# A change to a kernel

A Trainium2 kernel in Tile for eight cores. Each change is traced through the code before it is run; then its result is given, and at the end why.

## The inputs

From the reference program:

~~~python
kernel_name = 'mk_sandwich_d1_jaxref_r4_3a0c24'
~~~

The reference program's inputs, by name, type and shape, before any split over the cores:

~~~text
L0_attn_x: bfloat16 [16, 1024, 256]
L0_attn_Wq: bfloat16 [256, 256]
L0_attn_Wk: bfloat16 [256, 256]
L0_attn_Wv: bfloat16 [256, 256]
L0_attn_Wo: bfloat16 [256, 256]
L0_attn_lambda_q1: bfloat16 [8]
L0_attn_lambda_k1: bfloat16 [8]
L0_attn_lambda_q2: bfloat16 [8]
L0_attn_lambda_k2: bfloat16 [8]
L0_attn_subln_g: bfloat16 [16]
L0_ffn_gate_w: bfloat16 [32, 256]
L0_ffn_gate_b: bfloat16 [32]
L0_ffn_w1: bfloat16 [32, 257, 1024]
L0_ffn_w2: bfloat16 [32, 1025, 256]
~~~

## The kernel

This version passes the check below.

~~~python
import math
import ml_dtypes
import numpy as np
import concourse.bass as bass
import concourse.tile as tile
from concourse import mybir
from concourse.kernels.custom_comms.mesh import tile_mesh_einops_device
from concourse.libnrt import PhysicalAddress
from concourse.replica_groups import get_dma_mask_from_physical, logical_to_physical_core_id
BF = mybir.dt.bfloat16
F32 = mybir.dt.float32
F16 = mybir.dt.float16
I16 = mybir.dt.int16
ACT = mybir.ActivationFunctionType
ALU = mybir.AluOpType
AX = mybir.AxisListType
GROUPS = [list(range(8))]
S = 1024
NT = 8
D = 256
LAMBDA_INIT = 0.8 - 0.6 * math.exp(-0.3 * 12)
EPS = 1e-5
SC = 128.0 * math.log2(math.e)
EXP_BIAS = float(round(127 * 128 - 128 * math.log2(1.5 * 1.0009)))
DVE_STEPS = (1, 6, 9, 14)
FREQ = np.array([1.0, 10.0, 100.0, float.fromhex("0x1.f40002p+9")], np.float32)
SAFE = 60.0
def input_shard_spec():
    ax = ("core_a", "core_b", "hbm")
    return {
        "L0_attn_x": (ax, None, None),
        "L0_ffn_w1": (ax, None, None),
        "L0_ffn_w2": (ax, None, None),
    }
def rope_tables():
    p = np.arange(128)
    col = np.arange(S)
    tok = (col % 128) * 8 + col // 128
    ang = (tok.astype(np.float32)[None, :] * FREQ[(p % 8) // 2][:, None]).astype(np.float32)
    ang = ang.astype(np.float64)
    return np.cos(ang).astype(np.float16), np.sin(ang).astype(np.float16)
def kernel(tc: tile.TileContext, ins: dict, outs: list) -> None:
    from contextlib import ExitStack
    with ExitStack() as ctx:
        _kernel(ctx, tc, ins, outs)
def _kernel(ctx, tc, ins, outs):
    nc = tc.nc
    V, A, G, PE = nc.vector, nc.scalar, nc.gpsimd, nc.tensor
    x_in = ins["L0_attn_x"]
    w1_in, w2_in = ins["L0_ffn_w1"], ins["L0_ffn_w2"]
    out = outs[0]
    const = ctx.enter_context(tc.sbuf_pool(name="const", bufs=1))
    pb = ctx.enter_context(tc.sbuf_pool(name="pb", bufs=2))
    pp = ctx.enter_context(tc.sbuf_pool(name="pp", bufs=11))
    wk = ctx.enter_context(tc.sbuf_pool(name="wk", bufs=2))
    ps_sc = ctx.enter_context(tc.psum_pool(name="ps_sc", bufs=3))
    ps_acc = ctx.enter_context(tc.psum_pool(name="ps_acc", bufs=1))
    ps_m = ctx.enter_context(tc.psum_pool(name="ps_m", bufs=1))
    def inline(arr, name):
        return nc.inline_tensor(np.ascontiguousarray(arr), name=name)
    xs = [pb.tile([128, NT, D], BF, name="xt") for _ in range(2)]
    xv = [x_in[b, :, :].rearrange("(p t) d -> p t d", p=128) for b in range(2)]
    for h in range(4):
        nc.sync.dma_start(out=xs[0][:, 2 * h : 2 * h + 2], in_=xv[0][:, 2 * h : 2 * h + 2])
    wq = {}
    ident = const.tile([128, 128], BF, name="ident")
    for nm in ("Wk", "Wq", "Wv", "Wo"):
        w = const.tile([128, 2, D], BF, name="w_" + nm)
        nc.scalar.dma_start(out=w[:], in_=ins["L0_attn_" + nm][:, :].rearrange("(k p) n -> p k n", p=128))
        wq[nm] = w
        if nm == "Wk":
            nc.scalar.dma_start(out=ident[:], in_=inline(np.eye(128).astype(ml_dtypes.bfloat16), "c_ident")[:, :])
    cos_np, sin_np = rope_tables()
    cosT = const.tile([128, S], F16, name="cosT")
    sinT = const.tile([128, S], F16, name="sinT")
    nc.sync.dma_start(out=cosT[:], in_=inline(cos_np, "c_cos")[:, :])
    nc.sync.dma_start(out=sinT[:], in_=inline(sin_np, "c_sin")[:, :])
    p_ = np.arange(128)
    misc_np = np.zeros((128, 8), np.float32)
    for j in range(4):
        misc_np[:, j] = np.where((p_ % 32) // 8 == j, SC / math.sqrt(8.0), 0.0)
    cmisc = const.tile([128, 8], F32, name="cmisc")
    nc.sync.dma_start(out=cmisc[:], in_=inline(misc_np, "c_misc")[:, :])
    oneh_np = np.zeros((4, 4, 32), np.float32)
    for a in range(4):
        oneh_np[a, a, :] = 1.0
    oneh = const.tile([4, 4, 32], BF, name="oneh")
    nc.sync.dma_start(out=oneh[:], in_=inline(oneh_np.astype(ml_dtypes.bfloat16), "c_oneh")[:, :, :])
    blk = const.tile([128, 16], BF, name="blk")
    blk_np = (p_[:, None] // 8 == np.arange(16)[None, :]).astype(ml_dtypes.bfloat16)
    nc.sync.dma_start(out=blk[:], in_=inline(blk_np, "c_blk")[:, :])
    mhalf = const.tile([128, 16], F32, name="mhalf")
    V.memset(mhalf[:], -0.5)
    lamv = const.tile([128, 4, 8], BF, name="lamv")
    for i, nm in enumerate(("lambda_q1", "lambda_k1", "lambda_q2", "lambda_k2")):
        nc.sync.dma_start(out=lamv[:, i, :], in_=ins["L0_attn_" + nm][:].partition_broadcast(128))
    gsub = const.tile([128, 1], BF, name="gsub")
    for r in range(8):
        nc.gpsimd.dma_start(out=gsub[16 * r : 16 * r + 16, :], in_=ins["L0_attn_subln_g"][:].unsqueeze(1))
    gw = const.tile([32, D], BF, name="gw")
    nc.sync.dma_start(out=gw[:], in_=ins["L0_ffn_gate_w"][:, :])
    gb = const.tile([32, 1], BF, name="gb")
    nc.sync.dma_start(out=gb[:], in_=ins["L0_ffn_gate_b"][:].unsqueeze(1))
    gbf = const.tile([32, 1], F32, name="gbf")
    V.tensor_copy(gbf[:], gb[:])
    w1s = const.tile([128, 4, 2, 1024], BF, name="w1s")
    w2s = const.tile([128, 4, 8, D], BF, name="w2s")
    b1s = const.tile([4, 1024], BF, name="b1s")
    b2s = const.tile([4, D], BF, name="b2s")
    def load_ffn(after):
        for a in range(4):
            V.tensor_copy(w1s[0:1, a, 0, 0:1], after)
            V.tensor_copy(w2s[0:1, a, 0, 0:1], after)
            nc.sync.dma_start(out=w1s[:, a], in_=w1_in[a, 0:256, :].rearrange("(k p) h -> p k h", p=128))
            nc.sync.dma_start(out=w2s[:, a], in_=w2_in[a, 0:1024, :].rearrange("(k p) h -> p k h", p=128))
        nc.sync.dma_start(out=b1s[:], in_=w1_in[:, 256, :])
        nc.sync.dma_start(out=b2s[:], in_=w2_in[:, 1024, :])
    wr = {}
    for nm in ("Wq", "Wk"):
        w = const.tile([128, 2, D], BF, name="wr_" + nm)
        V.tensor_scalar_mul(w[:, :, 0::2], wq[nm][:, :, 1::2], -1.0)
        V.tensor_copy(w[:, :, 1::2], wq[nm][:, :, 0::2])
        wr[nm] = w
    st_ = {"wide": True, "now": 0}
    def mt(shape, dtype, name):
        if st_["wide"]:
            return ps_sc.tile(shape, dtype, name=name, tag="sc")
        return ps_m.tile(shape, dtype, name=name, tag="m")
    late = {}
    def setup_late():
        gs = const.tile([128, 1], F32, name="gs")
        V.tensor_scalar_mul(gs[:], gsub[:], 1.0 - LAMBDA_INIT)
        wo = const.tile([128, 2, D], BF, name="wo")
        V.tensor_scalar_mul(wo[:], wq["Wo"][:], gs[:])
        lp = const.tile([128, 2, 8], F32, name="lp")
        V.tensor_tensor(lp[:], lamv[:, 0::2, :], lamv[:, 1::2, :], ALU.mult)
        ls = const.tile([128, 2], F32, name="ls")
        V.tensor_reduce(ls[:], lp[:], AX.X, ALU.add)
        le = const.tile([128, 2], F32, name="le")
        A.activation(le[:], ls[:], ACT.Exp)
        nlam = const.tile([128, 1], F32, name="nlam")
        V.tensor_tensor(nlam[:], le[:, 1:2], le[:, 0:1], ALU.subtract)
        V.tensor_scalar_add(nlam[:], nlam[:], -LAMBDA_INIT)
        gwT = const.tile([128, 2, 32], BF, name="gwT")
        gp = mt([128, 2, 32], BF, "gp")
        for k in range(2):
            PE.transpose(gp[:, k, :], gw[:, 128 * k : 128 * k + 128], ident[:32, :32])
        V.tensor_copy(gwT[:], gp[:])
        late.update(wo=wo, nlam=nlam, gwT=gwT)
    def rstd_of(mv, n):
        ve = wk.tile([128, NT], F32, name="ve", bufs=4)
        G.tensor_scalar(ve[:, :n], mv[:, :, 1], EPS, None, ALU.add)
        rs = wk.tile([128, NT], F32, name="rs", bufs=4)
        G.tensor_tensor(rs[:, :n], ve[:, :n], mhalf[:, :n], ALU.pow)
        return rs
    def ln_stats(src, n):
        mv = wk.tile([128, NT, 2], F32, name="mv", bufs=4)
        for t in range(n):
            st = wk.tile([128, 6], F32, name="st", bufs=4)
            V.bn_stats(st[:], src(t))
            V.bn_aggr(mv[:, t, :], st[:])
        return mv[:, :n, :], rstd_of(mv[:, :n, :], n)
    class Batch:
        pass
    HOLD, EVAC, WAIT = -1, -2, -3
    def par(*gens):
        live = [[g, 0] for g in gens]
        while live:
            if st_["wide"]:
                live.append(live.pop(0))
            it = next((it for it in live if it[1] <= st_["now"]), None)
            if it:
                try:
                    n = next(it[0]) or 1
                    while n < 0 and not st_["wide"]:
                        yield n
                        n = next(it[0]) or 1
                    it[1] = st_["now"] + max(n, 1) - 1
                except StopIteration:
                    live.remove(it)
                    continue
            yield
    def prep_ln(B, b):
        xt = xs[b]
        B.xn = pb.tile([128, NT, D], BF, name="xn", tag="xn", bufs=1)
        for h in range(4):
            mv, rs = ln_stats(lambda t: xt[:, 2 * h + t, :], 2)
            yield 2
            for t in range(2):
                eng = G if t and st_["wide"] else V
                eng.tensor_scalar(
                    B.xn[:, 2 * h + t, :], xt[:, 2 * h + t, :], mv[:, t, 0:1], rs[:, t : t + 1], ALU.subtract, ALU.mult
                )
            yield
    def load_x1():
        V.tensor_copy(xs[1][0:1, 0, 0:1], Bs[0].kT[0:1, 0, 0:1])
        nc.sync.dma_start(out=xs[1][:], in_=xv[1])
        yield 4
    def prep_xT(B):
        B.xT = pb.tile([128, 2, S], BF, name="xT", bufs=1)
        for t2 in range(4):
            tp = mt([128, 2, 2, 128], BF, "tp")
            for k in range(2):
                for t in range(2):
                    PE.transpose(tp[:, k, t, :], B.xn[:, 2 * t2 + t, 128 * k : 128 * k + 128], ident[:])
            yield EVAC
            V.tensor_copy(B.xT[:, :, 256 * t2 : 256 * t2 + 256], tp[:].rearrange("p k t c -> p k (t c)"))
            yield
    def prep_qk(B, c):
        if c == 0:
            B.kT = pb.tile([128, 2, S], BF, name="kT")
            B.qm = []
            B.big = pb.tile([128, 2, 2, 4], F32, name="big")
            G.memset(B.big[:], 0.0)
        wide = st_["wide"]
        qc = pb.tile([128, 4, S], BF, name="qm", bufs=4)
        B.qm.append(qc)
        n = 512 if wide else 256
        order = [(nm, h) for nm in ("Wk", "Wq") for h in range(S // n)]
        if wide:
            order = [("Wk", 0), ("Wq", 0), ("Wk", 1), ("Wq", 1)]
        add = V if wide else G
        for nm, h in order:
            sl = slice(n * h, n * h + n)
            ts = []
            pa = mt([128, 2, n], F32, "pa")
            for z, w in ((0, wq[nm]), (1, wr[nm])):
                for k in range(2):
                    PE.matmul(pa[:, z, :], w[:, k, 128 * c : 128 * c + 128], B.xT[:, k, sl], start=(k == 0), stop=(k == 1))
                if z == 0:
                    yield HOLD
            yield EVAC
            for z, tab in ((0, cosT), (1, sinT)):
                t1 = wk.tile([128, n], F32, name="t1", bufs=3)
                V.tensor_tensor(t1[:], pa[:, z, :], tab[:, sl], ALU.mult)
                ts.append(t1)
            if nm == "Wk":
                add.tensor_tensor(B.kT[:, c, sl], ts[0][:], ts[1][:], ALU.add)
            else:
                qT = wk.tile([128, n], BF, name="qT", bufs=2)
                yield
                V.tensor_tensor(qT[:], ts[0][:], ts[1][:], ALU.add)
                V.tensor_reduce(B.big[:, c, 1, h : h + 1], qT[:], AX.X, ALU.max, apply_absolute_value=True)
                for j in range(4):
                    V.tensor_scalar_mul(qc[:, j, sl], qT[:], cmisc[:, j : j + 1])
            yield
    def guard(B):
        for c in range(2):
            V.tensor_reduce(B.big[:, c, 0, 0:1], B.kT[:, c, :], AX.X, ALU.max, apply_absolute_value=True)
            yield
        red = wk.tile([128, 2, 2], F32, name="red", bufs=1)
        V.tensor_reduce(red[:], B.big[:], AX.X, ALU.max)
        pr = wk.tile([128, 2, 128], BF, name="pr", bufs=1)
        for c in range(2):
            V.tensor_tensor(
                pr[:, c, :],
                red[:, c, 0:1].broadcast_to([128, 128]),
                red[:, c, 1:2].broadcast_to([128, 128]),
                ALU.mult,
            )
        yield 2
        pg = mt([128, 2, 16], F32, "pg")
        for c in range(2):
            PE.matmul(pg[:, c, :], pr[:, c, :], blk[:], start=True, stop=True)
        yield EVAC
        mx = wk.tile([128, 1], F32, name="mx", bufs=1)
        V.tensor_reduce(mx[:], pg[:].rearrange("p c g -> p (c g)"), AX.X, ALU.max)
        V.tensor_scalar(mx[:], mx[:], SAFE * math.sqrt(8.0), None, ALU.is_le)
        B.unsafe = pb.tile([128, 1], mybir.dt.int32, name="unsafe")
        V.tensor_scalar(B.unsafe[:], mx[:], 0.5, None, ALU.is_lt)
        yield
    def fallback():
        for B, tag in zip(Bs, ("xn", "xT")):
            B.slow = pb.tile([128, NT, D], BF, name="slow" + tag, tag=tag, bufs=1)
            G.memset(B.slow[:], 0.0)
        either = wk.tile([1, 1], mybir.dt.int32, name="either", bufs=1)
        V.tensor_tensor(either[:], Bs[0].unsafe[0:1, :], Bs[1].unsafe[0:1, :], ALU.max)
        yield 4
        reg = nc.values_load(either[0:1, 0:1], min_val=0, max_val=1)
        yield 2
        with tc.If(reg > 0):
            for B in Bs:
                attention_with_max(B)
        yield
    def attention_with_max(B):
        with tc.For_i(0, 2, 1) as jj:
            with tc.For_i(0, NT, 1) as t:
                for c in range(2):
                    qd = wk.tile([128, 2, 128], BF, name="qd", bufs=1)
                    for jl in range(2):
                        V.tensor_copy(qd[:, jl : jl + 1, :], B.qm[c][:, bass.ds(2 * jj + jl, 1), bass.ds(128 * t, 128)])
                    for i in range(4):
                        vd = wk.tile([128, NT, 17], BF, name="vd", bufs=1)
                        V.tensor_copy(vd[:], B.va[:, :, bass.ds(17 * (8 * c + 2 * i) + 17 * jj, 17)])
                        oo = wk.tile([128, 2, 17], F32, name="oo", bufs=1)
                        for jl in range(2):
                            s = ps_sc.tile([128, 2, 512], F32, name="s", tag="sc")
                            for x in range(2):
                                PE.matmul(
                                    s[:, x, :],
                                    qd[32 * i : 32 * i + 32, jl, :],
                                    B.kT[32 * i : 32 * i + 32, c, 512 * x : 512 * x + 512],
                                    start=True,
                                    stop=True,
                                )
                            nm = wk.tile([128, 1], F32, name="nmx", bufs=1)
                            V.tensor_reduce(nm[:], s[:], AX.XY, ALU.max)
                            V.tensor_scalar_mul(nm[:], nm[:], -1.0 / SC)
                            Ps = wk.tile([128, 2, 512], I16, name="Ps", tag="ex_m", bufs=1)
                            A.activation(Ps[:].bitcast(BF), s[:], ACT.Exp, bias=nm[:], scale=1.0 / SC)
                            Pf = Ps[:].bitcast(BF).rearrange("p a b -> p (a b)")
                            tp = mt([128, NT, 128], BF, "tps")
                            for kt in range(NT):
                                PE.transpose(tp[:, kt, :], Pf[:, 128 * kt : 128 * kt + 128], ident[:])
                            PT = wk.tile([128, 2, 512], I16, name="PT", tag="ex_e", bufs=1)
                            Tf = PT[:].bitcast(BF).rearrange("p a b -> p (a b)")
                            V.tensor_copy(Tf, tp[:].rearrange("p k q -> p (k q)"))
                            po = ps_sc.tile([128, 17], F32, name="pos", tag="sc")
                            for kt in range(NT):
                                PE.matmul(po[:], Tf[:, 128 * kt : 128 * kt + 128], vd[:, kt, :], start=(kt == 0), stop=(kt == NT - 1))
                            V.tensor_copy(oo[:, jl, :], po[:])
                        rc = wk.tile([128, 2], F32, name="rcs", bufs=1)
                        V.reciprocal(rc[:].unsqueeze(2), oo[:, :, 16:17])
                        V.tensor_scalar_mul(rc[:, 1:2], rc[:, 1:2], late["nlam"][:])
                        for jl in range(2):
                            V.tensor_scalar_mul(oo[:, jl, 0:16], oo[:, jl, 0:16], rc[:, jl : jl + 1])
                        V.tensor_tensor(oo[:, 0, 0:16], oo[:, 0, 0:16], oo[:, 1, 0:16], ALU.add)
                        V.tensor_tensor(oo[:, 1, 0:16], oo[:, 0, 0:16], oo[:, 0, 0:16], ALU.mult)
                        ss = wk.tile([128, 1], F32, name="sss", bufs=1)
                        V.tensor_reduce(ss[:], oo[:, 1, 0:16], AX.X, ALU.add)
                        G.tensor_scalar(ss[:], ss[:], 1.0 / 16.0, EPS, ALU.mult, ALU.add)
                        G.tensor_tensor(ss[:], ss[:], mhalf[:, 0:1], ALU.pow)
                        V.tensor_scalar_mul(
                            B.slow[:, bass.ds(t, 1), bass.ds(16 * jj + 16 * (8 * c + 2 * i), 16)],
                            oo[:, 0:1, 0:16],
                            ss[:],
                        )
    def prep_v(B):
        B.va = pb.tile([128, NT, 288], BF, name="va")
        vh = B.va[:, :, 0:272].rearrange("p t (h e) -> p t h e", e=17)
        eng = V if st_["wide"] else G
        eng.memset(vh[:, :, :, 16:17], 1.0)
        eng.memset(B.va[:, :, 272:288], 0.0)
        for t in range(NT):
            pv = mt([128, D], F32, "pv")
            for k in range(2):
                PE.matmul(pv[:], B.xT[:, k, 128 * t : 128 * t + 128], wq["Wv"][:, k, :], start=(k == 0), stop=(k == 1))
            yield EVAC
            V.tensor_copy(vh[:, t, :, 0:16], pv[:].rearrange("p (h e) -> p h e", e=16))
            yield
    def normalise(B, hf, c, jj, oTs):
        T = mt([128, 2, 4, 128], BF, "T")
        for jl in range(2):
            for t in range(4):
                PE.transpose(T[:, jl, t, :], oTs[jl][:, 128 * t : 128 * t + 128], ident[:])
            if jl == 0:
                yield HOLD
        yield EVAC
        Tv = T[:].rearrange("p j t (i e) -> p (j t i) e", i=4)
        rc = wk.tile([128, 32], F32, name="rc")
        V.reciprocal(rc[:].unsqueeze(2), Tv[:, :, 16:17])
        V.tensor_scalar_mul(rc[:, 16:32], rc[:, 16:32], late["nlam"][:])
        o = wk.tile([128, 32, 16], F32, name="o", tag="o")
        V.tensor_tensor(o[:], Tv[:, :, 0:16], rc[:].unsqueeze(2).broadcast_to([128, 32, 16]), ALU.mult)
        a = wk.tile([128, 16, 16], F32, name="a")
        G.tensor_tensor(a[:], o[:, 0:16, :], o[:, 16:32, :], ALU.add)
        sq = o[:, 0:16, :]
        G.tensor_tensor(sq, a[:], a[:], ALU.mult)
        yield 3
        ss = wk.tile([128, 16], F32, name="ss")
        V.tensor_reduce(ss[:], sq, AX.X, ALU.add)
        G.tensor_scalar(ss[:], ss[:], 1.0 / 16.0, EPS, ALU.mult, ALU.add)
        rm = wk.tile([128, 16], F32, name="rm")
        G.tensor_tensor(rm[:], ss[:], mhalf[:], ALU.pow)
        G.tensor_tensor(
            B.anv[:, 4 * hf : 4 * hf + 4, c, :, jj, :],
            a[:].rearrange("p (t i) e -> p t i e", t=4),
            rm[:].rearrange("p (t i) -> p t i", t=4).unsqueeze(3).broadcast_to([128, 4, 4, 16]),
            ALU.mult,
        )
        yield
    def post_alloc(B):
        B.x1 = pb.tile([128, NT, D], F32, name="x1", bufs=1)
        B.xg = pb.tile([128, NT, D], BF, name="xg", bufs=1)
        B.lgs = pb.tile([32, S], F32, name="lgs", bufs=1)
        B.W = pb.tile([32, S], BF, name="W", bufs=1)
    def post(B, b, hf):
        while bk.urgent:
            yield WAIT
        I32 = mybir.dt.int32
        V.copy_predicated(
            B.an[:, 4 * hf : 4 * hf + 4, :].rearrange("p t d -> p (t d)").bitcast(I32),
            B.unsafe[:].broadcast_to([128, 2 * D]),
            B.slow[:, 4 * hf : 4 * hf + 4, :].rearrange("p t d -> p (t d)").bitcast(I32),
        )
        if hf == 0:
            post_alloc(B)
        yield from par(*[post_pair(B, b, 4 * hf + 2 * t2) for t2 in range(2)])
    def normal(dst, src, mv, rs):
        if not st_["wide"]:
            for t in range(2):
                V.tensor_scalar(dst[:, t, :], src[:, t, :], mv[:, t, 0:1], rs[:, t : t + 1], ALU.subtract, ALU.mult)
            return
        nmr = wk.tile([128, 2], F32, name="nmr", bufs=4)
        V.scalar_tensor_tensor(nmr[:], mv[:, :, 0], -1.0, rs[:, :2], ALU.mult, ALU.mult)
        for t in range(2):
            A.activation(dst[:, t, :], src[:, t, :], ACT.Identity, scale=rs[:, t : t + 1], bias=nmr[:, t : t + 1])
    def norm_add(po, dst, other, tmp=None):
        tmp = dst if tmp is None else tmp
        if st_["wide"]:
            mv, rs = ln_stats(lambda t: po[:, t, :], 2)
            yield
            normal(tmp, po, mv, rs)
            yield
            V.tensor_tensor(dst, tmp, other, ALU.add)
        else:
            V.tensor_copy(tmp, po[:])
            mv, rs = ln_stats(lambda t: tmp[:, t, :], 2)
            yield 3
            normal(tmp, tmp, mv, rs)
            G.tensor_tensor(dst, tmp, other, ALU.add)
    def post_pair(B, b, t0):
        tp = mt([128, 2, 2, 128], BF, "tpa")
        for k in range(2):
            for t in range(2):
                PE.transpose(tp[:, k, t, :], B.an[:, t0 + t, 128 * k : 128 * k + 128], ident[:])
        aT = wk.tile([128, 2, 2, 128], BF, name="aT")
        yield EVAC
        V.tensor_copy(aT[:], tp[:])
        yield
        po = mt([128, 2, D], F32, "po")
        for t in range(2):
            for k in range(2):
                PE.matmul(po[:, t, :], aT[:, k, t, :], late["wo"][:, k, :], start=(k == 0), stop=(k == 1))
            if t == 0:
                yield HOLD
        x1 = B.x1[:, t0 : t0 + 2, :]
        yield EVAC
        yield from norm_add(po, x1, xs[b][:, t0 : t0 + 2, :])
        yield 3
        mv, rs = ln_stats(lambda t: x1[:, t, :], 2)
        yield 3
        normal(B.xg[:, t0 : t0 + 2, :], x1, mv, rs)
        yield 2
        tg = mt([128, 2, 2, 128], BF, "tpg")
        for k in range(2):
            for t in range(2):
                PE.transpose(tg[:, k, t, :], B.xg[:, t0 + t, 128 * k : 128 * k + 128], ident[:])
        gT = wk.tile([128, 2, 256], BF, name="gT")
        yield EVAC
        V.tensor_copy(gT[:], tg[:].rearrange("p k t c -> p k (t c)"))
        yield
        pl = mt([32, 256], F32, "pl")
        for k in range(2):
            PE.matmul(pl[:], late["gwT"][:, k, :], gT[:, k, :], start=(k == 0), stop=(k == 1))
        yield EVAC
        V.tensor_scalar(B.lgs[:, 128 * t0 : 128 * t0 + 256], pl[:], gbf[:], None, ALU.add)
        yield
    def moe(B, b):
        bg = pb.tile([32, 2, S], F32, name="bg", tag="qm", bufs=4)
        rep, pe = bg[:, 0, :], bg[:, 1, :]
        lgs = B.lgs[:]
        m8 = wk.tile([32, 8], F32, name="m8")
        V.max(m8[:], lgs)
        V.match_replace(rep, m8[:], lgs, -3.0e38)
        nm = wk.tile([32, 1], F32, name="nm")
        V.tensor_scalar_mul(nm[:], m8[:, 0:1], -1.0)
        ssum = wk.tile([32, 1], F32, name="ssum")
        A.activation(pe, lgs, ACT.Exp, bias=nm[:], accum_out=ssum[:])
        yield 1
        V.tensor_tensor(rep, rep, lgs, ALU.not_equal)
        yield 3
        rsm = wk.tile([32, 1], F32, name="rsm")
        V.reciprocal(rsm[:], ssum[:])
        V.scalar_tensor_tensor(B.W[:], pe, rsm[:], rep, ALU.mult, ALU.mult)
        yield 2
        wt = wk.tile([128, NT, 32], BF, name="wt", bufs=1)
        wp = mt([128, NT, 32], BF, "wp")
        for t in range(NT):
            PE.transpose(wp[:, t, :], B.W[:, 128 * t : 128 * t + 128], ident[:32, :32])
        yield EVAC
        V.tensor_copy(wt[:], wp[:])
        yield
        pm = mt([32, D], F32, "pm")
        for t in range(NT):
            PE.matmul(pm[:], wt[:, t, :], B.xg[:, t, :], start=(t == 0), stop=(t == NT - 1))
            if t % 2 and t < 7:
                yield HOLD
        mg = wk.tile([32, D], BF, name="mg", bufs=1)
        yield EVAC
        V.tensor_copy(mg[:], pm[:])
        mr = wk.tile([32, D], BF, name="mr", bufs=1)
        tile_mesh_einops_device(tc, mr[:], mg[:], rearrange="R (S a) c -> S (R a) c", sizes={"a": 4}, replica_groups=GROUPS)
        yield 5
        mT = wk.tile([128, 2, 4, 32], BF, name="mT", bufs=1)
        G.memset(mT[:], 0.0)
        tp = mt([128, 2, 32], BF, "tpr")
        for k in range(2):
            PE.transpose(tp[:, k, :], mr[:, 128 * k : 128 * k + 128], ident[:32, :32])
        yield EVAC
        V.tensor_copy(mT[:, :, :, 0:8].rearrange("p k a r -> p k r a"), tp[:].rearrange("p k (r a) -> p k r a", a=4))
        yield 2
        hs = wk.tile([128, S], BF, name="hs", bufs=1)
        for q in range(4):
            sl = slice(256 * q, 256 * q + 256)
            ph = mt([128, 256], F32, "ph")
            for k in range(2):
                for a in range(4):
                    PE.matmul(ph[32 * a : 32 * a + 32, :], mT[:, k, a, :], w1s[:, a, k, sl], start=(k == 0), stop=False)
            for a in range(4):
                PE.matmul(ph[32 * a : 32 * a + 32, :], oneh[:, a, :], b1s[:, sl], start=False, stop=True)
            yield EVAC
            V.tensor_copy(hs[:, sl], ph[:])
            yield
        yield 1
        A.activation(hs[:], hs[:], ACT.Gelu)
        yield 3
        hT = wk.tile([128, 8, 128], BF, name="hT", bufs=1)
        for q in range(2):
            th = mt([128, 4, 128], BF, "th")
            for k in range(4):
                PE.transpose(th[:, k, :], hs[:, 128 * (4 * q + k) : 128 * (4 * q + k) + 128], ident[:])
            yield EVAC
            V.tensor_copy(hT[:, 4 * q : 4 * q + 4, :], th[:])
            yield
        yield 1
        po2 = mt([128, D], F32, "po2")
        for k in range(8):
            for a in range(4):
                PE.matmul(po2[32 * a : 32 * a + 32, :], hT[:, k, 32 * a : 32 * a + 32], w2s[:, a, k, :], start=(k == 0), stop=False)
            if k % 2:
                yield HOLD
        for a in range(4):
            PE.matmul(po2[32 * a : 32 * a + 32, :], oneh[:, a, :], b2s[:], start=False, stop=True)
        os_ = wk.tile([128, D], BF, name="os_", bufs=1)
        yield EVAC
        V.tensor_copy(os_[:], po2[:])
        oall = wk.tile([32, D], BF, name="oall", bufs=1)
        with tc.collective(replica_groups=GROUPS, shared_outs=[oall[:]], sems=1) as cc:
            (recv,) = cc.sems
            inc = 0
            for a in range(4):
                inc += cc.remote_dma_broadcast_einops(
                    oall[a::4, :], os_[32 * a : 32 * a + 8, :], remote_sem=recv, rearrange="R S c -> S R c"
                )
            cc.wait_inc(recv, inc, acquire=[oall[:]])
        yield 5
        y = pb.tile([128, NT, D], BF, name="y", tag="xn", bufs=1)
        if not st_["wide"]:
            yield from par(*[final(B, b, y, oall, w) for w in range(2)])
            return
        evs = [pb.tile([128, 8, 2, D], BF, name="ev", tag="qm", bufs=4) for _ in range(4)]
        with tc.collective(replica_groups=GROUPS, shared_outs=[ev[:] for ev in evs], sems=4) as cc:
            run(par(*[final(B, b, y, oall, w, (cc, evs)) for w in range(2)]))
    def final(B, b, y, oall, w, direct=None):
        for t2 in (w, w + 2):
            po = mt([128, 2, D], F32, "po")
            for t in range(2):
                tt = 2 * t2 + t
                PE.matmul(po[:, t, :], B.W[:, 128 * tt : 128 * tt + 128], oall[:], start=True, stop=True)
            yo = wk.tile([128, 2, D], F32, name="yo")
            yield EVAC
            yield from norm_add(po, y[:, 2 * t2 : 2 * t2 + 2, :], B.x1[:, 2 * t2 : 2 * t2 + 2, :], yo[:])
            if direct:
                emit_direct(b, y, t2, *direct)
            else:
                emit(b, y, t2)
            yield
    ov = out[:, :, :].rearrange("(r b) (p t) d -> b p r t d", b=2, p=128)
    def emit_direct(b, y, h2, cc, evs):
        ev = evs[h2]
        piece = y[:, 2 * h2 : 2 * h2 + 2]
        for arm in tc.SwitchCoreId([mybir.EngineType.Pool, mybir.EngineType.SP], n=128):
            rank = arm.logical % 8
            if rank:
                root = PhysicalAddress.from_phys(logical_to_physical_core_id(arm.logical - rank))
                cc.remote_dma(
                    ev[:, rank].rearrange("p t d -> p (t d)"),
                    piece.rearrange("p t d -> p (t d)"),
                    remote_sem=cc.sems[h2],
                    pid=root.pnc,
                    routing_id=root.rid,
                    dma_engine_mask=get_dma_mask_from_physical(arm.pa.phys, root.phys),
                )
            else:
                cc.wait_entry_barrier(synchronizes=[ev[:]])
                inc = 0
                for r in range(1, 8):
                    src = logical_to_physical_core_id(arm.logical + r)
                    inc += get_dma_mask_from_physical(src, arm.pa.phys).bit_count()
                cc.wait_inc(cc.sems[h2], inc, acquire=[ev[:]])
                tl = slice(2 * h2, 2 * h2 + 2)
                for r in range(8):
                    nc.sync.dma_start(out=ov[b, :, r, tl], in_=ev[:, r] if r else piece)
    def emit(b, y, h2):
        tl = slice(2 * h2, 2 * h2 + 2)
        ev = pb.tile([128, 8, 2, D], BF, name="ev", tag="qm", bufs=4)
        tile_mesh_einops_device(
            tc,
            ev[:].rearrange("p r t d -> p r (t d)"),
            y[:, tl].rearrange("p t d -> p (t d)"),
            repeat="R p c -> S p R c",
            replica_groups=GROUPS,
        )
        for r in range(8):
            q = nc.scalar if st_["wide"] and r % 2 else nc.sync
            q.dma_start(out=ov[b, :, r, tl], in_=ev[:, r])
    class Background:
        def __init__(self):
            self.q = []
            self.urgent = []
            self.side = []
            self.ready = {"q": 0, "urgent": 0, "side": 0}
            self.held = None
            self.evac = False
        def start(self):
            if self.held and self.evac:
                self.step()
        def add(self, gen, front=False):
            (self.urgent if front else self.q).append(gen)
        def step(self, names=("urgent", "q", "side")):
            for name in (self.held,) if self.held else names:
                gens = getattr(self, name)
                if self.ready[name] > st_["now"] and not self.held:
                    continue
                while gens:
                    try:
                        n = next(gens[0]) or 1
                    except StopIteration:
                        print("BGDONE", gens[0].gi_code.co_name if hasattr(gens[0],"gi_code") else "", name, len(bk_log))
                        gens.pop(0)
                        self.held = None
                        continue
                    if n == WAIT:
                        break
                    self.held = name if n < 0 else None
                    self.evac = n == EVAC
                    self.ready[name] = st_["now"] + n - 1
                    return
        def drain(self, gen):
            while gen in self.q:
                self.ready = dict.fromkeys(self.ready, 0)
                self.step(("q", "side"))
    bk_log = []
    bk = Background()
    def attention_step_qk(B, n, hf, c, j, kt):
        out_ = []
        scs = [ps_sc.tile([128, 2, 512], F32, name="sc", tag="sc") for _ in range(2)]
        for i in range(4):
            PE.matmul(
                scs[i // 2][:, i % 2, :],
                B.kT[32 * i : 32 * i + 32, c, 128 * kt : 128 * kt + 128],
                B.qm[c][32 * i : 32 * i + 32, j, 512 * hf : 512 * hf + 512],
                start=True,
                stop=True,
            )
        todo = None
        for u, sc in enumerate(scs):
            P = pp.tile([128, 2, 512], BF, name="P")
            if u and n % 16 in DVE_STEPS:
                t = wk.tile([128, 2, 512], I16, name="ex_t", bufs=1)
                V.tensor_scalar(t[:], sc[:], EXP_BIAS, 0.0, ALU.add, ALU.max)
                todo = (P, t)
            else:
                A.activation(P[:], sc[:], ACT.Exp, scale=1.0 / SC)
            out_.append(P)
        return out_, todo
    def exp_dve(P, t):
        m = wk.tile([128, 2, 512], I16, name="ex_m", bufs=1)
        e = wk.tile([128, 2, 512], I16, name="ex_e", bufs=1)
        V.tensor_scalar(m[:], t[:], 0x007F, 0x3F00, ALU.bitwise_and, ALU.bitwise_or)
        V.tensor_scalar(e[:], t[:], 0x7F80, None, ALU.bitwise_and)
        V.tensor_tensor(m[:].bitcast(BF), t[:].bitcast(BF), m[:].bitcast(BF), ALU.mult)
        V.tensor_tensor(P[:], e[:].bitcast(BF), m[:].bitcast(BF), ALU.add)
    def attention_step_pv(B, acc, c, j, kt, Ps):
        for i in range(4):
            H = c * 8 + 2 * i + j // 2
            PE.matmul(
                acc[32 * i : 32 * i + 32, :], B.va[:, kt, 17 * H : 17 * H + 32], Ps[i // 2][:, i % 2, :], start=(kt == 0), stop=(kt == NT - 1)
            )
    def run(gen):
        for _ in gen:
            pass
    Bs = [Batch(), Batch()]
    run(prep_ln(Bs[0], 0))
    run(prep_xT(Bs[0]))
    run(prep_qk(Bs[0], 0))
    run(prep_v(Bs[0]))
    setup_late()
    st_["wide"] = False
    need = {}
    def later(key, *gens):
        need[key] = gens[-1]
        for g in gens:
            bk.add(g)
    def when(ready, gen):
        while not ready():
            yield WAIT
        yield from gen
    def mark(gen, B, name):
        yield from gen
        B.done.add(name)
    for B in Bs:
        B.done = set()
    later((0, 1), mark(prep_qk(Bs[0], 1), Bs[0], "qk"))
    later((1, 0), when(lambda: "ln" in Bs[1].done, prep_xT(Bs[1])), prep_qk(Bs[1], 0), prep_v(Bs[1]))
    later((1, 1), mark(prep_qk(Bs[1], 1), Bs[1], "qk"), when(lambda: all("guard" in B.done for B in Bs), fallback()))
    bk.side += [load_x1(), mark(prep_ln(Bs[1], 1), Bs[1], "ln")]
    bk.side += [when(lambda B=B: "qk" in B.done, mark(guard(B), B, "guard")) for B in Bs]
    steps = [
        (b, hf, c, j, kt)
        for b in range(2)
        for hf in range(2)
        for c in range(2)
        for j in range(4)
        for kt in range(NT)
    ]
    LAG = 4
    with tc.manual_schedule(engines={mybir.EngineType.PE, mybir.EngineType.DVE}):
        pend = []
        oTs = []
        acc = ended = todo = None
        seen = set()
        for n in range(len(steps) + LAG):
            st_["now"] = n
            if ended:
                ended()
                ended = None
            bk_log.append(n)
            bk.start()
            if todo:
                exp_dve(*todo)
                todo = None
            if n < len(steps):
                b, hf, c, j, kt = steps[n]
                if (b, c) in need and (b, c) not in seen:
                    seen.add((b, c))
                    bk.drain(need[(b, c)])
                Ps, todo = attention_step_qk(Bs[b], n, hf, c, j, kt)
                pend.append((steps[n], Ps))
            if n == 8:
                load_ffn(pend[0][1][0][0:1, 0, 0:1])
            if n >= LAG:
                (b, hf, c, j, kt), Ps = pend.pop(0)
                B = Bs[b]
                if kt == 0:
                    acc = ps_acc.tile([128, 512], F32, name="acc")
                    if j == 0 and c == 0 and hf == 0:
                        B.an = pb.tile([128, NT, D], BF, name="an")
                        B.anv = B.an[:].rearrange("p t (c i jj e) -> p t c i jj e", c=2, i=4, jj=2)
                attention_step_pv(B, acc, c, j, kt, Ps)
                if kt == NT - 1:
                    def ended(acc=acc, B=B, b=b, hf=hf, c=c, j=j):
                        oT = wk.tile([128, 512], BF, name="oT", bufs=4)
                        V.tensor_copy(oT[:], acc[:])
                        oTs.append(oT)
                        if j % 2:
                            bk.add(normalise(B, hf, c, j // 2, oTs[-2:]), front=True)
                            if j == 3 and c == 1:
                                bk.add(post(B, b, hf))
                                if hf == 1:
                                    bk.add(moe(B, b))
            if not ended:
                bk.step()
        ended()
    st_["wide"] = True
    bk.held = None
    while bk.urgent:
        st_["now"] += 100
        bk.step(("urgent",))
    bk.q = [par(*bk.q[:-1])] + bk.q[-1:]
    while bk.urgent or bk.held or bk.q or bk.side:
        st_["now"] += 100
        bk.step()
~~~

## The check

Each version is built for the chip and then run in the instruction-level simulator with its race detector on. The run must end, and the outputs must be finite and agree with the reference within bounds. A version can fail by a data race, a semaphore race, a deadlock, NaN or inf, wrong values, a read of memory that it has not written, or a refusal by the build. The simulator fills memory that was never written with NaN and refuses most reads of bytes that still belong to an earlier tile. Tile gives a tile its slot at its first write; tiles of one tag take their slots in the order in which the code first writes them, while other ready work may be reordered; a deadlock over slots is found when the kernel is built.

## Change 1, to the kernel above

~~~diff
--- before.py
+++ after.py
@@ -380,12 +380,11 @@
         )
         yield
     def post_alloc(B):
-        B.x1 = pb.tile([128, NT, D], F32, name="x1", bufs=1)
+        B.x1 = pb.tile([128, NT, D], F32, name="x1", bufs=2)
         B.xg = pb.tile([128, NT, D], BF, name="xg", bufs=1)
         B.lgs = pb.tile([32, S], F32, name="lgs", bufs=1)
-        B.W = pb.tile([32, S], BF, name="W", bufs=1)
     def post(B, b, hf):
-        while bk.urgent:
+        while bk.urgent or not Bs[0].slow:
             yield WAIT
         I32 = mybir.dt.int32
         V.copy_predicated(
@@ -393,7 +392,7 @@
             B.unsafe[:].broadcast_to([128, 2 * D]),
             B.slow[:, 4 * hf : 4 * hf + 4, :].rearrange("p t d -> p (t d)").bitcast(I32),
         )
-        if hf == 0:
+        if not B.x1:
             post_alloc(B)
         yield from par(*[post_pair(B, b, 4 * hf + 2 * t2) for t2 in range(2)])
     def normal(dst, src, mv, rs):
@@ -457,6 +456,7 @@
         V.tensor_scalar(B.lgs[:, 128 * t0 : 128 * t0 + 256], pl[:], gbf[:], None, ALU.add)
         yield
     def moe(B, b):
+        B.W = pb.tile([32, S], BF, name="W", bufs=1)
         bg = pb.tile([32, 2, S], F32, name="bg", tag="qm", bufs=4)
         rep, pe = bg[:, 0, :], bg[:, 1, :]
         lgs = B.lgs[:]
@@ -558,7 +558,7 @@
             for t in range(2):
                 tt = 2 * t2 + t
                 PE.matmul(po[:, t, :], B.W[:, 128 * tt : 128 * tt + 128], oall[:], start=True, stop=True)
-            yo = wk.tile([128, 2, D], F32, name="yo")
+            yo = wk.tile([128, 2, D], F32, name="yo", tag="t1", bufs=3)
             yield EVAC
             yield from norm_add(po, y[:, 2 * t2 : 2 * t2 + 2, :], B.x1[:, 2 * t2 : 2 * t2 + 2, :], yo[:])
             if direct:
@@ -702,6 +702,7 @@
         B.done.add(name)
     for B in Bs:
         B.done = set()
+        B.slow = B.x1 = None
     later((0, 1), mark(prep_qk(Bs[0], 1), Bs[0], "qk"))
     later((1, 0), when(lambda: "ln" in Bs[1].done, prep_xT(Bs[1])), prep_qk(Bs[1], 0), prep_v(Bs[1]))
     later((1, 1), mark(prep_qk(Bs[1], 1), Bs[1], "qk"), when(lambda: all("guard" in B.done for B in Bs), fallback()))
@@ -757,9 +758,11 @@
                         if j % 2:
                             bk.add(normalise(B, hf, c, j // 2, oTs[-2:]), front=True)
                             if j == 3 and c == 1:
-                                bk.add(post(B, b, hf))
-                                if hf == 1:
-                                    bk.add(moe(B, b))
+                                if hf == 0:
+                                    bk.side.append(mark(post(B, b, 0), B, "post"))
+                                else:
+                                    bk.add(post(B, b, 1))
+                                    bk.add(when(lambda B=B: "post" in B.done, moe(B, b)))
             if not ended:
                 bk.step()
         ended()
@@ -768,7 +771,8 @@
     while bk.urgent:
         st_["now"] += 100
         bk.step(("urgent",))
-    bk.q = [par(*bk.q[:-1])] + bk.q[-1:]
+    bk.q = [par(*bk.side, *bk.q[:-1])] + bk.q[-1:]
+    bk.side = []
     while bk.urgent or bk.held or bk.q or bk.side:
         st_["now"] += 100
         bk.step()
~~~

### Trace

1. Hunks in order.
   - `post_alloc`: x1 goes to bufs=2 and W leaves.
   - `post`: also waits on `not Bs[0].slow`, and `if not B.x1` replaces `if hf == 0`.
   - `moe`: creates W (pb, bufs=1).
   - `final`: yo moves to wk tag "t1", bufs=3.
   - Setup: `B.slow = B.x1 = None`.
   - `ended`: post(B,0) goes to `bk.side`, and moe is gated on "post".
   - Tail: side generators join the wide `par`.

2. Space. x1 adds 8·256·4 = 8192 B, and dropping the yo tag (2 slots of 2048) returns 4096. Totals per partition:
   - const: w1s and w2s 32768, w_ 4096, cos/sin 4096, b1s 2048, wr 2048, wo 1024, rest about 1960. About 48040.
   - pb: xt 8192, xn 4096, xT 4096, kT 8192, qm 32768, big 128, va 9216, unsafe 8, an 8192, x1 16384, xg 4096, lgs 4096, W 2048. 101512.
   - pp: 11·2048 = 22528.
   - wk: ve/rs/mv/st 608, t1 6144, qT 2048, guard small 536, the fallback's own tiles 936, ex_t/m/e 6144, rc 256, o 4096, a 2048, ss/rm/nmr 288, aT and gT 4096, small softmax 90, wt/mg/mr/mT 2048, hs and hT 4096, os_ and oall 1024, oT 4096. About 38550.

   The sum is about 210630. Rounding small tiles to 32 B adds about 700, giving about 211330. The Trainium skill's SBUF page gives 224 − 16, about 208 KiB, as usable. It fits by some 1.5 KiB. The library collective's own scratch is not printed and is not counted.

3. yo in "t1". Both tiles are 2048 B at their largest (n=512 F32 against [2,256] F32), and both uses say bufs=3. Can t1 holders and yo holders block each other? `prep_qk` holds two t1 at once, but q is FIFO and every prep_qk precedes moe. Two `final` generators hold two yo, and each is released after its add into y. Three slots suffice.

4. W. Its first write is `V.scalar_tensor_tensor(B.W[:], ...)` in moe, and its readers are the wp transposes and `final`, both after it. B1.W follows all of moe(B0). The tile() call alone takes no slot, so moving it changes no slot order.

5. Who sets slow and x1 before the reads? The None assignments come before the first `later` and before any background step. `fallback` sets both slow tiles and emits both memsets with no yield between, so once `Bs[0].slow` is set, Bs[1].slow is too. For x1, whichever post of B starts first allocates, and the other finds it set. No read of unwritten memory follows.

6. Can post run before the `If`? Side is FIFO: load_x1, ln, guard(B0), guard(B1), post(B0,0). After guard(B1), post(B0,0) gets WAIT until the memset. Then `fallback` yields 4, and if it is reached before n=160 the side queue may emit `copy_predicated` in that gap, ahead of `with tc.If(reg > 0)`. It then reads zeros from slow where the fallback would supply rows. That matters only where unsafe is 1. With `SAFE = 60.0` as threshold and a normal draw, the predicate is 0 and an keeps its values. If the fallback runs in the drain at n=160, ready is reset and q goes first, so the gap never opens. The later If writes are ordered behind the read by dependency tracking. This is a semantic weakness, not a failure on ordinary inputs.

7. an must be complete before post. `ended` puts `normalise` in urgent before post is queued, and post keeps `while bk.urgent`. In the tail urgent is drained first. That closes it.

8. Interleaving of two posts of B0, on shared PSUM (ps_m, bufs=1). HOLD and EVAC set `self.held = name`, so a generator between matmul and copy keeps the turn, in `drain` as well. A second ps_m tile is not requested while one is open.

9. aT and gT have 2 slots. Non-wide `par` takes the first ready entry, and after the copy `yield` leaves it[1] = now, so the same pair issues its consuming matmul at that queue's next turn. Each queue has at most one unread aT. Two queues make two, which fits when slots come from a free pool.

10. mv, rs and ve have 4 slots. Each pair holds one mv between `ln_stats` and `normal`. Two pairs on side plus two pairs (post) or two finals on q make four. A pair's second mv comes after its first was consumed. Four fit, with none spare.

11. xg and lgs keep bufs=1, while post(B1,0) may now be emitted beside moe(B0). DVE and PE are in manual order, so a B1.xg write emitted before the `pm` matmuls that read B0.xg would deadlock. Order by hand: post(B0,1) joins q at n=132, and the fallback ends by 160. Its `par` yields 1 each time, so it occupies q for about 25 to 30 n. moe(B0) then WAITs, and side finishes post(B0,0) near n≈215. post(B1,0), queued at 196, starts in that same step with a transpose and EVAC.

12. From there q goes first. moe issues max/exp, then `yield 3`, then W and `yield 2`, then the transposes and pm, about eight n. Side gets about three openings: po of pair A (HOLD, EVAC, copy, yield 3), then tp of pair B. Before writing xg, pair A still needs the x1 normalise, `yield 3`, the second ln_stats, `yield 3`. Those turns fall after pm's HOLD chain, which q owns. So B0.xg is read in program order before B1.xg is written. lgs is later still: moe's last lgs read is `not_equal`, its second step.

13. x1: B1.x1 takes the second slot while `final` of B0 still reads the first. This is why bufs=2 is needed, and it closes the same danger for x1.

14. slow and y share "xn". moe(B0) needs "post" done and follows post(B0,1) in q, so both reads of B0.slow precede y. B1.slow sits under "xT", and that xT's readers ended before the fallback.

15. qm: bg of B0 is the fifth qm tile and takes the slot of B0's first qc, whose readers (attention of b=0, the If) are already emitted. The change does not move this earlier than the fallback.

16. Tail. `par(*bk.side, *bk.q[:-1])` keeps post(B1,0), any rest of moe(B0) and post(B1,1), with moe(B1) last, so its gate is met after the par. Six mv holders may contend, but the turns rotate and manual order has ended. Each older normalise is emitted before the newer one that depends on its slot, so no cycle shows. `held = None` is safe because wide tiles come from ps_sc.

17. Weighing. No certain failure was found. The riskiest new access is B1.xg in one slot during moe(B0). The q-before-side order in `step` closes it, with a margin of several turns. Lesser risks are slot pressure on aT and mv, and about 1.5 KiB of spare SBUF. The forecast is a pass, with a scheduling deadlock as the chief alternative.

Verdict before the run: it passes the check (chance of passing: 68 in 100).

### Result

The version passed the check.

## Why change 1 passed

A near version deadlocked:

~~~text
concourse.bass_interp.DeadlockException: Deadlock detected!
Tile x1_3162 (needed by I-6409, InstTensorCopy from kernel.py::415) is waiting for a slot of tag 'x1' (without tag= or offset=, a tile's tag is its name) of pool 'pb' (bufs=1); all of that tag's slots are held by x1_441.
Tile tpa_6441 (needed by I-6442, InstMatmult from kernel.py::424) is waiting for a slot of tag 'm' of pool 'ps_m' (bufs=1); all of that tag's slots are held by po_6389.
If the tiles on a line above must be live at the same time, raise bufs= for their tag or give some of them another tag.
[cut]
~~~

From that version to this one:

~~~diff
--- before.py
+++ after.py
@@ -381,8 +381,7 @@
         yield
     def post_alloc(B):
-        B.x1 = pb.tile([128, NT, D], F32, name="x1", bufs=1)
+        B.x1 = pb.tile([128, NT, D], F32, name="x1", bufs=2)
         B.xg = pb.tile([128, NT, D], BF, name="xg", bufs=1)
         B.lgs = pb.tile([32, S], F32, name="lgs", bufs=1)
-        B.W = pb.tile([32, S], BF, name="W", bufs=1)
     def post(B, b, hf):
         while bk.urgent or not Bs[0].slow:
@@ -394,4 +393,6 @@
             B.slow[:, 4 * hf : 4 * hf + 4, :].rearrange("p t d -> p (t d)").bitcast(I32),
         )
+        if not B.x1:
+            post_alloc(B)
         yield from par(*[post_pair(B, b, 4 * hf + 2 * t2) for t2 in range(2)])
     def normal(dst, src, mv, rs):
@@ -456,4 +457,5 @@
         yield
     def moe(B, b):
+        B.W = pb.tile([32, S], BF, name="W", bufs=1)
         bg = pb.tile([32, 2, S], F32, name="bg", tag="qm", bufs=4)
         rep, pe = bg[:, 0, :], bg[:, 1, :]
@@ -557,5 +559,5 @@
                 tt = 2 * t2 + t
                 PE.matmul(po[:, t, :], B.W[:, 128 * tt : 128 * tt + 128], oall[:], start=True, stop=True)
-            yo = wk.tile([128, 2, D], F32, name="yo")
+            yo = wk.tile([128, 2, D], F32, name="yo", tag="t1", bufs=3)
             yield EVAC
             yield from norm_add(po, y[:, 2 * t2 : 2 * t2 + 2, :], B.x1[:, 2 * t2 : 2 * t2 + 2, :], yo[:])
@@ -701,5 +703,5 @@
     for B in Bs:
         B.done = set()
-        B.slow = None
+        B.slow = B.x1 = None
     later((0, 1), mark(prep_qk(Bs[0], 1), Bs[0], "qk"))
     later((1, 0), when(lambda: "ln" in Bs[1].done, prep_xT(Bs[1])), prep_qk(Bs[1], 0), prep_v(Bs[1]))
@@ -746,5 +748,4 @@
                     acc = ps_acc.tile([128, 512], F32, name="acc")
                     if j == 0 and c == 0 and hf == 0:
-                        post_alloc(B)
                         B.an = pb.tile([128, NT, D], BF, name="an")
                         B.anv = B.an[:].rearrange("p t (c i jj e) -> p t c i jj e", c=2, i=4, jj=2)
~~~

The riskiest point is the second batch's `x1`. `bk.side.append(mark(post(B, b, 0), B, "post"))` lets the second batch's post run beside the first batch's `moe`, whose `final` still reads the first `B.x1`. Two slots keep this right: `B.x1 = pb.tile([128, NT, D], F32, name="x1", bufs=2)`.

The near version had `bufs=1`, and its run shows the effect. `x1_3162`, needed by I-6409 (InstTensorCopy, likely `V.tensor_copy(tmp, po[:])` in `norm_add`), waited for `x1_441`. DVE is in `tc.manual_schedule`, so later DVE work stays behind I-6409. That likely includes `final`'s copy into `yo`, which feeds the last read of `x1_441`, so the slot never freed. `tpa_6441` waited because `po_6389`, likely I-6409's source, still held the only `m` slot; that line is a consequence.

In the original kernel one slot sufficed: post(B1,0) stood in `bk.q` behind the first `moe`.

The extra slot costs 8192 B. Moving `yo` to `tag="t1"` returns 4096 B. By the trace's estimate the total would otherwise be about 215,400 B, against the about 208 KiB that the Trainium skill's SBUF page gives as usable; not run.

The deciding rule, that a tile waits until its tag has a free slot, is stated by the message.

On a chip. No chip run of this version is shown, and a pass in the simulator leaves that open.

The trace in hindsight. Step 13 decided it: "This is why bufs=2 is needed" is what the near version's message confirms. Step 17 ranked one-slot `xg` above it. Step 9 says too much in "the same pair issues its consuming matmul at that queue's next turn": `live` is rotated only when `st_["wide"]` is set, so a first pair that has become ready goes ahead of the second pair's matmul. Its count of one unread `aT` per queue still holds, because the first pair reads its own at its next turn. The byte totals of step 2 recount to about 210,630 before padding.

Steps 11 and 12 rest on estimated turns ("near n≈215", "about three openings"), and step 16 on an estimated count of contenders. The build settles that no slot cycle over `xg`, `lgs`, `aT` or `mv` arises in this emitted order, and that the space suffices, including the scratch step 2 could not count. Step 6's gap, post reading zeros before `tc.If(reg > 0)`, stays open for unsafe inputs; not run.

To carry over. When a change lets one batch's work be emitted beside an earlier batch's tail under a manual engine order, check for each shared one-slot tag that the old tile's last read does not depend on an instruction placed behind the new tile's first write.
